# A change to a kernel

A Trainium2 kernel in Tile for eight cores. Each change is traced through the code before it is run; then its result is given, and at the end why.

## The inputs

From the reference program:

~~~python
kernel_name = 'mk_seq_postln_d1_jaxref_r4_8d1ddb'
~~~

The reference program's inputs, by name, type and shape, before any split over the cores:

~~~text
L0_attn_x: bfloat16 [4, 1024, 512]
L0_attn_Wq: bfloat16 [512, 1024]
L0_attn_Wk: bfloat16 [512, 256]
L0_attn_Wv: bfloat16 [512, 256]
L0_attn_Wo: bfloat16 [1024, 512]
L0_attn_lambda_q1: bfloat16 [32]
L0_attn_lambda_k1: bfloat16 [32]
L0_attn_lambda_q2: bfloat16 [32]
L0_attn_lambda_k2: bfloat16 [32]
L0_attn_gn_w: bfloat16 [1024]
L0_attn_gn_b: bfloat16 [1024]
L0_ffn_W_up: bfloat16 [2048, 512]
L0_ffn_W_gate: bfloat16 [2048, 512]
L0_ffn_W_down: bfloat16 [512, 2048]
~~~

## The kernel

This version passes the check below. Parts that the changes do not touch are left out, as marked.

~~~python
import math
import ml_dtypes
import numpy as np
import concourse.bass as bass
import concourse.tile as tile
from concourse import mybir
BF = mybir.dt.bfloat16
F32 = mybir.dt.float32
I32 = mybir.dt.int32
ACT = mybir.ActivationFunctionType
ALU = mybir.AluOpType
AX = mybir.AxisListType
ENG = mybir.EngineType
GROUP = [list(range(8))]
T = 1024
SCALE = 1.0 / math.sqrt(32.0)
# ... lines 17 to 31 left out
def _tables():
# ... lines 33 to 36 left out
    rot = np.zeros((128, 128), np.float32)
    for p in range(0, 128, 2):
        rot[p + 1, p] = -1.0
        rot[p, p + 1] = 1.0
    ident = np.eye(128, dtype=np.float32)
# ... lines 42 to 47 stand in the diff
    out = outs[0]
    cossin_np, rotid_np, blk_np = _tables()
    cs_d = nc.inline_tensor(cossin_np, name="cs_tab")
    ri_d = nc.inline_tensor(rotid_np, name="ri_tab")
    bo_d = nc.inline_tensor(blk_np, name="bo_tab")
    with (
# ... lines 54 to 64 stand in the diff
        rotid = cp.tile([128, 256], BF, name="rotid")
        rot = rotid[:, 0:128]
        ident = rotid[:, 128:256]
        wk1 = cp.tile([128, 4, 64], BF, name="wk1")
        wq = cp.tile([128, 4, 256], BF, name="wq")
# ... lines 70 to 76 left out
        gnwb = cp.tile([128, 2, 2], BF, name="gnwb")
        bones = cp.tile([128, 128], F32, name="bones")
        wo = cp.tile([128, 8, 512], BF, name="wo")
        xres = cp.tile([128, 4, 512], BF, name="xres")
# ... lines 81 to 91 left out
        for n, k in enumerate(("q1", "k1", "q2", "k2")):
            nc.sync.dma_start(out=lam4[:, n, :], in_=ins["L0_attn_lambda_" + k][None, :].to_broadcast([128, 32]))
# ... lines 94 to 98 left out
        nc.sync.dma_start(out=gnwb[:, 0, :], in_=ins["L0_attn_gn_w"][:].rearrange("(b p) -> p b", p=128))
        nc.sync.dma_start(out=gnwb[:, 1, :], in_=ins["L0_attn_gn_b"][:].rearrange("(b p) -> p b", p=128))
        nc.sync.dma_start(out=bones[:], in_=bo_d[:, :])
        nc.sync.dma_start(out=wo[:], in_=ins["L0_attn_Wo"][:, :].rearrange("(k p) d -> p k d", p=128))
        nc.sync.dma_start(out=xres[:], in_=x[:, bass.ds(pid * 128, 128), :].rearrange("b p d -> p b d"))
        warm = cp.tile([128, 512], BF, name="warm")
        nc.vector.memset(warm[:], 0.0)
        vaug = [cp.tile([128, 8, 65], BF, name=f"va{b}") for b in range(2)]
        neghalf = cp.tile([128, 2], F32, name="neghalf")
        nc.gpsimd.memset(neghalf[:], -0.5)
        for b in range(2):
            nc.gpsimd.memset(vaug[b][:, :, 64:65], 1.0)
        onesf = cp.tile([128, 128], F32, name="onesf")
        nc.gpsimd.memset(onesf[:], 1.0 / (2048 * 512))
        tri = cp.tile([128, 128], BF, name="tri")
        nc.gpsimd.memset(tri[:], 1.0)
        nc.gpsimd.affine_select(out=tri[:], in_=tri[:], pattern=[[1, 128]], compare_op=ALU.is_ge, fill=0.0, base=0, channel_multiplier=-1)
        one1 = cp.tile([128, 1], F32, name="one1")
        nc.gpsimd.memset(one1[:], 1.0)
# ... lines 118 to 126 stand in the diff
                self.b = b
                self.xT = bp.tile([128, 4, T], BF, tag="big", name=f"xT{b}")
                self.state = {}
            def xpose(self, n, act=False):
                b = self.b
                pt = psM.tile([128, 2, 4, 128], BF, tag="m", name=f"pt{b}_{n}")
# ... lines 133 to 140 left out
            def proj(self, h, blk, dense=False):
                b = self.b
                if dense:
                    pp = psS.tile([128, 2, 512], F32, tag="S", name=f"pp{b}{h}{blk}")
                    dst, rdst = pp[:, 0, :], pp[:, 1, :]
                else:
                    pp = psM.tile([128, 512], F32, tag="m", name=f"pp{b}{h}{blk}")
# ... lines 148 to 151 left out
                def evac():
                    qs = wp.tile([128, 512], BF, tag="qs", bufs=3, name=f"qs{b}{h}{blk}")
                    nc.scalar.copy(out=qs[:], in_=dst)
                    t1 = wp.tile([128, 512], BF, tag="t1", name=f"t1{b}{h}{blk}")
                    eng = nc.vector if dense else nc.gpsimd
                    eng.tensor_tensor(out=t1[:], in0=qs[:], in1=cs[:, 0, h * 512 : h * 512 + 512], op=ALU.mult)
                    self.state[h, blk] = (qs, t1, rdst)
                if dense:
                    evac()
                else:
                    return evac
            def rope(self, h, blk):
                b, qr = self.b, qk[self.b]
                qs, t1, pr = self.state.pop((h, blk))
                if pr is None:
                    prt = psM.tile([128, 512], F32, tag="m", name=f"pr{b}{h}{blk}")
                    pr = prt[:]
                nc.tensor.matmul(pr, lhsT=rot, rhs=qs[:], start=True, stop=True)
                t2 = wp.tile([128, 512], BF, tag="t2", name=f"t2{b}{h}{blk}")
                nc.vector.tensor_tensor(out=t2[:], in0=pr, in1=cs[:, 1, h * 512 : h * 512 + 512], op=ALU.mult)
                nc.vector.tensor_tensor(out=qr[:, blk, h * 512 : (h + 1) * 512], in0=t1[:], in1=t2[:], op=ALU.add)
            def vproj(self, h):
                b = self.b
                pv = psM.tile([128, 4, 64], F32, tag="m", name=f"pv{b}{h}")
                for n in range(4):
                    for k in range(4):
                        nc.tensor.matmul(pv[:, n, :], lhsT=self.xT[:, k, (4 * h + n) * 128 : (4 * h + n + 1) * 128], rhs=wv[:, k, :], start=(n == 0 and k == 0), stop=(k == 3), skip_group_check=True)
                nc.vector.tensor_copy(out=vaug[b][:, 4 * h : 4 * h + 4, 0:64], in_=pv[:])
# ... lines 180 to 189 left out
            def dense(self):
                self.xpose(0)
                self.xpose(2, act=True)
                self.proj(0, 2, True)
                self.proj(0, 0, True)
                self.rope(0, 2)
                self.xpose(4)
                self.proj(0, 1, True)
                self.rope(0, 0)
                self.xpose(6, act=True)
                self.vproj(0)
                self.rope(0, 1)
                self.proj(1, 2, True)
                self.proj(1, 0, True)
                self.rope(1, 2)
                if self.b == 0:
                    ternary_abs(0)
                self.proj(1, 1, True)
                self.rope(1, 0)
                if self.b == 0:
                    ternary_abs(1)
                self.vproj(1)
                self.rope(1, 1)
                if self.b == 0:
                    ternary_abs(2)
            def half_units(self, h):
                u = [lambda n=n: self.xpose(4 * h + 2 * n) for n in range(2)]
                u.append(lambda: self.proj(h, 2))
                u.append(lambda: self.vproj(h))
                u.append(lambda: self.rope(h, 2))
                u.append(lambda: self.proj(h, 0))
                u.append(lambda: self.rope(h, 0))
                u.append(lambda: self.proj(h, 1))
                u.append(lambda: self.rope(h, 1))
                return u
        W = {}
        W["part"] = cp.tile([128, 3], F32, name="wpart")
        def ternary_abs(n):
            nc.scalar.activation(out=wnat[:, 3, :], in_=wnat[:, n, :], func=ACT.Abs, accum_out=W["part"][:, n : n + 1])
        def ternary_gather():
            allp = cp.tile([128, 8, 3], F32, name="allp")
            with tc.collective(replica_groups=GROUP, shared_outs=[allp[:]], sems=1) as cc:
                (s0,) = cc.sems
                inc = cc.remote_dma_broadcast_einops(allp[:], W["part"][:], remote_sem=s0, repeat="R p f -> S p R f")
                cc.wait_inc(s0, inc, acquire=[allp[:]])
            W["allp"] = allp
        def ternary_scale():
            tot = cp.tile([128, 3], F32, name="wtot")
            nc.vector.tensor_reduce(out=tot[:], in_=W["allp"][:].rearrange("p r f -> p f r"), axis=AX.X, op=ALU.add)
            pw = psM.tile([128, 512], F32, tag="m", name="pw")
            nc.tensor.matmul(pw[:, 0:3], lhsT=onesf[:], rhs=tot[:], start=True, stop=True)
            sc = cp.tile([128, 3], F32, name="wsc")
            nc.vector.tensor_scalar(out=sc[:], in0=pw[:, 0:3], scalar1=1e-8, scalar2=None, op0=ALU.add)
            th = cp.tile([128, 2, 3], F32, name="wth")
            nc.vector.tensor_scalar(out=th[:, 0, :], in0=sc[:], scalar1=0.5, scalar2=None, op0=ALU.mult)
            nc.vector.tensor_scalar(out=th[:, 1, :], in0=sc[:], scalar1=-0.5, scalar2=None, op0=ALU.mult)
            ssum = cp.tile([128, 1], F32, name="ssum")
            nc.vector.tensor_tensor(out=ssum[:], in0=sc[:, 1:2], in1=sc[:, 2:3], op=ALU.mult)
            nc.vector.tensor_tensor(out=ssum[:], in0=ssum[:], in1=th[:, 0, 0:1], op=ALU.mult)
            W["th"], W["ssum"] = th, ssum
            W["wsend"] = bp.tile([128, 3072], BF, tag="big", name="wsend")
        def ternary_quant(n, half):
            sl = slice(half * 512, half * 512 + 512)
            w, c, th = wnat[:, n, sl], wnat[:, 3, sl], W["th"]
            nc.vector.tensor_scalar(out=c, in0=w, scalar1=th[:, 0, n : n + 1], scalar2=None, op0=ALU.is_gt)
            nc.vector.tensor_scalar(out=w, in0=w, scalar1=th[:, 1, n : n + 1], scalar2=-1.0, op0=ALU.is_ge, op1=ALU.add)
            nc.gpsimd.tensor_tensor(out=w, in0=w, in1=c, op=ALU.add)
        def ternary_pose(n):
            tq = wnat[:, n, :]
            na, nb = (2, 4) if n < 2 else (4, 2)
            ws = W["wsend"][:, n * 1024 : (n + 1) * 1024].rearrange("p (k a c) -> p a k c", k=nb, a=na)
            pt = psM.tile([128, na, nb, 128], BF, tag="m", name=f"wtp{n}")
            for i in range(na):
                for k in range(nb):
                    s = (i * nb + k) * 128
                    nc.tensor.transpose(pt[:, i, k, :], tq[:, s : s + 128], ident)
            nc.vector.tensor_copy(out=ws, in_=pt[:])
        def ternary_send():
            wall = cp.tile([128, 8, 3072], BF, name="wall")
            with tc.collective(replica_groups=GROUP, shared_outs=[wall[:]], sems=1) as cc:
                (s0,) = cc.sems
                inc = cc.remote_dma_broadcast_einops(wall[:], W["wsend"][:], remote_sem=s0, repeat="R p f -> S p R f")
# ... lines 272 to 301 stand in the diff
                    )
            Stile[u] = S
        post = []
        def flush():
# ... lines 306 to 343 stand in the diff
            nc.vector.tensor_copy(out=ac[:], in_=acc[:])
            nc.vector.reciprocal(out=rl, in_=ac[:, :, 64])
            cf = wp.tile([128, 4], F32, tag="cf", name=f"cf{b}{i}{blk}")
            nc.vector.tensor_tensor(out=cf[:], in0=rl, in1=lamrow[:], op=ALU.mult)
            nrm = wp.tile([128, 2, 2, 64], F32, tag="nrm", name=f"nrm{b}{i}{blk}")
            nc.gpsimd.tensor_tensor(out=nrm[:].rearrange("p a m f -> p (a m) f"), in0=ac[:, :, 0:64], in1=cf[:, :, None].to_broadcast([128, 4, 64]), op=ALU.mult)
            nc.gpsimd.tensor_tensor(out=O[:, blk, :].rearrange("p (a f) -> p a f", a=2), in0=nrm[:, :, 0, :], in1=nrm[:, :, 1, :], op=ALU.add)
        def transpose_O(b, i):
            O, OT = Os.pop((b, i)), OTs[b]
            po = psM.tile([128, 2, 128], BF, tag="m", name=f"po{b}{i}")
            for blk in range(2):
# ... lines 355 to 364 stand in the diff
            nc.vector.tensor_reduce(out=ext[:, 0:1], in_=flat, axis=AX.X, op=ALU.min)
            nc.vector.tensor_reduce(out=ext[:, 1:2], in_=flat, axis=AX.X, op=ALU.max)
            tot = cp.tile([128, 1], F32, name=f"rsum{b}")
            nc.vector.tensor_reduce(out=tot[:], in_=flat, axis=AX.X, op=ALU.add)
            bad = cp.tile([128, 1], F32, name=f"bad{b}")
            nc.vector.tensor_scalar(out=bad[:], in0=ext[:, 0:1], scalar1=RL_LO, scalar2=None, op0=ALU.is_ge)
            nc.vector.scalar_tensor_tensor(out=bad[:], in0=ext[:, 1:2], scalar=RL_HI, in1=bad[:], op0=ALU.is_le, op1=ALU.mult)
            nc.vector.scalar_tensor_tensor(out=bad[:], in0=tot[:], scalar=64 * RL_HI, in1=bad[:], op0=ALU.is_le, op1=ALU.mult)
            nc.vector.tensor_scalar(out=bad[:], in0=bad[:], scalar1=-1.0, scalar2=1.0, op0=ALU.mult, op1=ALU.add)
            W["bad", b] = bad
        def guard_flag(b):
            bad = W["bad", b]
            pb = psM.tile([1, 1], F32, tag="m", name=f"pb{b}")
            nc.tensor.matmul(pb[:], lhsT=bad[:], rhs=one1[:], start=True, stop=True)
            flag = cp.tile([1, 1], I32, name=f"flag{b}")
            nc.vector.tensor_copy(out=flag[:], in_=pb[:])
            W["flag", b] = flag
        def guard(b):
            flag = W["flag", b]
            rv = nc.values_load(flag[0:1, 0:1], skip_runtime_bounds_check_because="only compared with zero")
            with tc.If(rv > 0):
                exact_attention(b)
        def exact_attention(b):
            qr, va, OT = qk[b], vaug[b], OTs[b]
            qflat = qr[:].rearrange("p c t -> p (c t)")
            OTflat = OT[:].rearrange("p c t -> p (c t)")
# ... lines 391 to 393 left out
            mx = wp.tile([128, 1], F32, tag="xm", bufs=1, name=f"xm{b}")
            rl = wp.tile([128, 4], F32, tag="xrl", bufs=1, name=f"xrl{b}")
            nrm = wp.tile([128, 2, 2, 64], F32, tag="xn", bufs=1, name=f"xn{b}")
            O = wp.tile([128, 128], BF, tag="xO", bufs=1, name=f"xO{b}")
            qsel = wp.tile([128, 128], BF, tag="xq", bufs=1, name=f"xq{b}")
            nc.gpsimd.memset(msk[:], 0.0)
# ... lines 400 to 406 stand in the diff
                        for h in range(2):
                            Sx = psM.tile([128, 512], F32, tag="m", name=f"xS{b}{rg}{h}")
                            nc.tensor.matmul(Sx[:], lhsT=qsel[ps, :], rhs=qr[ps, 2, h * 512 : (h + 1) * 512], start=True, stop=True)
                            nc.vector.tensor_tensor(out=sx[:, h * 512 : (h + 1) * 512], in0=Sx[:], in1=msk[:, bass.ds(T - i * 128 + h * 512, 512)], op=ALU.add)
                        nc.vector.tensor_reduce(out=mx[:], in_=sx[:], axis=AX.X, op=ALU.max)
                        nc.vector.tensor_scalar(out=sx[:], in0=sx[:], scalar1=mx[:, 0:1], scalar2=None, op0=ALU.subtract)
                        nc.scalar.activation(out=xe[:, 0, :], in_=sx[:], func=ACT.Exp, scale=SCALE)
                        pt = psM.tile([128, 8, 128], BF, tag="m", name=f"xp{b}{rg}")
# ... lines 415 to 417 left out
                        for j in range(8):
                            nc.tensor.matmul(acc[:, rg, :], lhsT=xe[:, 1, j * 128 : (j + 1) * 128], rhs=va[:, j, :], start=(rg == 0 and j == 0), stop=(j == 7), skip_group_check=True)
                    nc.vector.reciprocal(out=rl[:], in_=acc[:, :, 64])
                    nc.vector.tensor_tensor(out=nrm[:].rearrange("p a m f -> p (a m) f"), in0=acc[:, :, 0:64], in1=rl[:, :, None].to_broadcast([128, 4, 64]), op=ALU.mult)
                    nc.vector.scalar_tensor_tensor(
# ... lines 423 to 434 stand in the diff
                nc.vector.bn_aggr(out=mv[:, blk, :], in_=bst[b][:, blk, :, :].rearrange("p a b -> p (a b)"))
            sq = cp.tile([128, 2, 1], F32, name=f"sq{b}")
            nc.vector.tensor_tensor(out=sq[:], in0=mv[:, :, 0:1], in1=mv[:, :, 0:1], op=ALU.mult)
            nc.vector.tensor_tensor(out=mv[:, :, 1:2], in0=mv[:, :, 1:2], in1=sq[:], op=ALU.add)
            W["mv", b] = mv
        def group_norm_b(b):
            mv, OT = W["mv", b], OTs[b]
            pg = psM.tile([128, 512], F32, tag="m", name=f"pg{b}")
# ... lines 443 to 446 left out
            nc.vector.tensor_tensor(out=gv[:], in0=gs[:, :, 0], in1=gs[:, :, 0], op=ALU.mult)
            nc.vector.tensor_tensor(out=gv[:], in0=gs[:, :, 1], in1=gv[:], op=ALU.subtract)
            nc.vector.tensor_scalar(out=gv[:], in0=gv[:], scalar1=1e-5, scalar2=None, op0=ALU.add)
            nc.gpsimd.tensor_tensor(out=gv[:], in0=gv[:], in1=neghalf[:], op=ALU.pow)
            ga = cp.tile([128, 2], F32, name=f"ga{b}")
            nc.vector.tensor_tensor(out=ga[:], in0=gv[:], in1=gn08[:, 0, :], op=ALU.mult)
            gc = cp.tile([128, 2], F32, name=f"gc{b}")
            nc.vector.tensor_tensor(out=gc[:], in0=gs[:, :, 0], in1=ga[:], op=ALU.mult)
            nc.vector.tensor_tensor(out=gc[:], in0=gn08[:, 1, :], in1=gc[:], op=ALU.subtract)
            snd = bp.tile([128, 8, 256], BF, tag="snd", bufs=1, name=f"snd{b}")
            for blk in range(2):
                nc.vector.tensor_scalar(
                    out=snd[:, :, blk * 128 : (blk + 1) * 128],
                    in0=OT[:, blk, :].rearrange("p (r t) -> p r t", r=8),
                    scalar1=ga[:, blk : blk + 1], scalar2=gc[:, blk : blk + 1], op0=ALU.mult, op1=ALU.add,
                )
            W["snd", b] = snd
        def norm_send(b):
            snd = W["snd", b]
            rcv = cp.tile([128, 8, 256], BF, name=f"rcv{b}")
            col = tc.collective(replica_groups=GROUP, shared_outs=[rcv[:]], sems=1)
            cc = col.__enter__()
            (s0,) = cc.sems
            inc = cc.remote_dma_broadcast_einops(rcv[:], snd[:], remote_sem=s0, rearrange="R p S f -> S p R f")
            rcvs[b] = rcv
            def arrive():
                cc.wait_inc(s0, inc, acquire=[rcv[:]])
                col.__exit__(None, None, None)
            return arrive
        rcvs = {}
        def layernorm(u, o, nm):
            st = wp.tile([128, 6], F32, tag="lnst", name=f"lnst{nm}")
            nc.vector.bn_stats(out=st[:], in_=u)
            mv = wp.tile([128, 2], F32, tag="lnmv", name=f"lnmv{nm}")
            nc.vector.bn_aggr(out=mv[:], in_=st[:])
            rs = wp.tile([128, 1], F32, tag="lnrs", name=f"lnrs{nm}")
            nc.vector.tensor_scalar(out=rs[:], in0=mv[:, 1:2], scalar1=1e-5, scalar2=None, op0=ALU.add)
            nc.gpsimd.tensor_tensor(out=rs[:], in0=rs[:], in1=neghalf[:, 0:1], op=ALU.pow)
            return lambda: nc.vector.tensor_scalar(out=o, in0=u, scalar1=mv[:, 0:1], scalar2=rs[:, 0:1], op0=ALU.subtract, op1=ALU.mult)
        class Ffn:
            def __init__(self, b):
                self.b = b
                self.x1 = cp.tile([128, 2, 512], BF, name=f"x1{b}")
                self.x1T = cp.tile([128, 4, 256], BF, name=f"x1T{b}")
# ... lines 491 to 508 stand in the diff
                b = self.b
                pt = psM.tile([128, 4, 128], BF, tag="m", name=f"px{b}{g}")
# ... lines 511 to 559 stand in the diff
                cc = col.__enter__()
                (s0,) = cc.sems
                inc = cc.remote_dma_broadcast_einops(oall[:], self.y2[:, g, :], remote_sem=s0, repeat="R p f -> S p R f")
                def store():
                    cc.wait_inc(s0, inc, acquire=[oall[:]])
# ... lines 565 to 573 stand in the diff
        nlam = cp.tile([128, 1], F32, name="nlam")
        lamrow = cp.tile([128, 4], F32, name="lamrow")
        gn08 = cp.tile([128, 2, 2], F32, name="gn08")
        def lambdas():
            nc.vector.tensor_tensor(out=lprod[:], in0=lam4[:, 0:4:2, :], in1=lam4[:, 1:4:2, :], op=ALU.mult)
            nc.vector.tensor_reduce(out=lsum[:], in_=lprod[:], axis=AX.X, op=ALU.add)
            nc.scalar.activation(out=lexp[:], in_=lsum[:], func=ACT.Exp)
            nc.vector.tensor_tensor(out=nlam[:], in0=lexp[:, 1:2], in1=lexp[:, 0:1], op=ALU.subtract)
            nc.vector.tensor_scalar(out=nlam[:], in0=nlam[:], scalar1=-0.2, scalar2=None, op0=ALU.add)
            nc.vector.memset(lamrow[:], 1.0)
            nc.vector.tensor_copy(out=lamrow[:, 1:4:2], in_=nlam[:].to_broadcast([128, 2]))
        ffn0, ffn1 = Ffn(0), Ffn(1)
# ... lines 586 to 695 stand in the diff
~~~

## The check

Each version is built for the chip and then run in the instruction-level simulator with its race detector on. The run must end, and the outputs must be finite and agree with the reference within bounds. A version can fail by a data race, a semaphore race, a deadlock, NaN or inf, wrong values, a read of memory that it has not written, or a refusal by the build. The simulator fills memory that was never written with NaN and refuses most reads of bytes that still belong to an earlier tile. Tile gives a tile its slot at its first write; tiles of one tag take their slots in the order in which the code first writes them, while other ready work may be reordered; a deadlock over slots is found when the kernel is built. The race detector takes semaphore waits and drains, with what follows from them, as order. Queue order serves between TensorE's matmuls and transposes, except in the row-tile case below; on another engine it does not order a compute instruction's write after an earlier compute instruction's read, whatever the distance. It also counts as data races, when nothing orders them, two engines on one PSUM bank and 32-partition quadrant, reads included; two matmuls from different row tiles of one tiling mode into one bank and quadrant; and two Pool instructions in which different Q7 cores both read or both write the same 16 partitions, the cores being counted from each operand's start partition. A wait on an engine's compute instruction covers its earlier compute instructions. Most reads of SBUF or PSUM bytes last written under another tensor's name are refused, padding included.

## Change 1, to the kernel above

~~~diff
--- before.py
+++ after.py
@@ -42,6 +42,21 @@
     blk = np.kron(np.eye(2), np.ones((64, 64))).astype(np.float32) / 64.0
     bf = ml_dtypes.bfloat16
     return cossin.astype(bf), np.concatenate([rot, ident], axis=1).astype(bf), blk
+class Slots:
+    def tile(self, *a, **k):
+        return self.pool.tile(*a, **k)
+class Two:
+    def __init__(self, pool):
+        self.pool, self.order, self.held = pool, ["m0", "m1"], set()
+    def tile(self, shape, dtype, tag=None, name=None, hold=False):
+        free = [t for t in self.order if t not in self.held]
+        t = free[0]
+        self.order.remove(t)
+        self.order.append(t)
+        if hold:
+            self.held.add(t)
+            self.last = t
+        return self.pool.tile(shape, dtype, tag=t, name=name)
 def kernel(tc, ins, outs):
     nc = tc.nc
     x = ins["L0_attn_x"]
@@ -54,11 +69,12 @@
         tc.tile_pool(name="const", bufs=1) as cp,
         tc.tile_pool(name="big", bufs=5) as bp,
         tc.tile_pool(name="work", bufs=2) as wp,
-        tc.tile_pool(name="psS", bufs=3, space=bass.MemoryType.PSUM) as psS,
-        tc.tile_pool(name="psM", bufs=2, space=bass.MemoryType.PSUM) as psM,
+        tc.tile_pool(name="psM", bufs=1, space=bass.MemoryType.PSUM) as psM_,
         tc.manual_schedule(engines={ENG.PE, ENG.Activation, ENG.Pool, ENG.DVE}),
     ):
         pid = nc.sync.partition_id()
+        psS = Slots()
+        psM = Two(psM_)
         xt = [bp.tile([128, 8, 512], BF, tag="big", name=f"x{b}") for b in range(2)]
         xsrc = [x[bass.ds((pid // 4) * 2 + b, 1), :, :].rearrange("o (n p) d -> p (o n) d", p=128) for b in range(2)]
         cs_src = cs_d[:, :].rearrange("p (c t) -> p c t", c=2)
@@ -118,9 +134,6 @@
         wk = cp.tile([128, 4, 2, 64], BF, name="wk")
         for c in range(2):
             nc.vector.tensor_copy(out=wk[:, :, c, :], in_=wk1[:])
-        pwarm = psS.tile([128, 2, 512], F32, tag="S", name="pwarm")
-        for n in range(10):
-            nc.tensor.matmul(pwarm[:, n % 2, :], lhsT=warm[:, 0:128], rhs=warm[:], start=True, stop=True)
         qk = [cp.tile([128, 3, T], BF, name=f"qr{b}") for b in range(2)]
         class Project:
             def __init__(self, b):
@@ -272,30 +285,28 @@
                 cc.wait_inc(s0, inc, acquire=[wall[:]])
             W["wall"] = wall
         OTs = [bp.tile([128, 2, T], BF, tag="OT", bufs=2, name=f"OT{b}") for b in range(2)]
-        bst = [cp.tile([128, 2, 2, 6], F32, name=f"bst{b}") for b in range(2)]
+        bst = [cp.tile([128, 2, 4, 6], F32, name=f"bst{b}") for b in range(2)]
         rls = [cp.tile([128, 16, 4], F32, name=f"rl{b}") for b in range(2)]
         Os = {}
         seen = [set(), set()]
-        steps = []
+        quads = []
         for b in range(2):
-            for i in range(8):
+            for i in range(7, 3, -1):
                 for blk in range(2):
-                    for j0 in range(0, i + 1, 4):
-                        steps.append((b, i, blk, j0, min(4, i + 1 - j0)))
+                    for ii in (i, 7 - i):
+                        quads += [(b, ii, blk, j) for j in range(ii + 1)]
+        steps = [quads[n : n + 3] for n in range(0, len(quads), 3)]
         NS = len(steps)
+        HALF = NS // 2
         Stile, etile, accs = {}, {}, {}
-        def scores(u, warmup=False):
-            b, i, blk, j0, n = steps[u]
-            qr = qk[b]
-            S = [psS.tile([128, 2, 512], F32, tag="S", name=f"S{u}_{p}") for p in range(2)]
-            if warmup:
-                nc.tensor.matmul(S[0][:, 0, :], lhsT=warm[:, 0:128], rhs=warm[:], start=True, stop=True)
-            for jj in range(n):
-                j = j0 + jj
+        def scores(u):
+            S = psS.tile([128, 3, 4, 128], F32, tag="S", name=f"S{u}")
+            for q, (b, i, blk, j) in enumerate(steps[u]):
+                qr = qk[b]
                 for rg in range(4):
                     ps = slice(rg * 32, rg * 32 + 32)
                     nc.tensor.matmul(
-                        S[rg // 2][:, rg % 2, jj * 128 : (jj + 1) * 128],
+                        S[:, q, rg, :],
                         lhsT=qr[ps, 2, j * 128 : (j + 1) * 128],
                         rhs=qr[ps, blk, i * 128 : (i + 1) * 128],
                         start=True, stop=True, skip_group_check=True,
@@ -306,38 +317,32 @@
             while post:
                 post.pop(0)()
         def exps(u):
-            b, i, blk, j0, n = steps[u]
-            e = wp.tile([128, 4, 512], BF, tag="e", bufs=5, name=f"e{u}")
-            for p in range(2):
-                nc.scalar.activation(out=e[:, 2 * p : 2 * p + 2, 0 : n * 128], in_=Stile[u][p][:, :, 0 : n * 128], func=ACT.Exp, scale=SCALE)
-                flush()
+            e = wp.tile([128, 3, 4, 128], BF, tag="e", bufs=5, name=f"e{u}")
+            nc.scalar.activation(out=e[:].rearrange("p q m t -> p (q m t)"), in_=Stile.pop(u)[:].rearrange("p q m t -> p (q m t)"), func=ACT.Exp, scale=SCALE)
+            flush()
             etile[u] = e
         def mask(u):
-            b, i, blk, j0, n = steps[u]
-            if j0 + n == i + 1:
-                dg = etile[u][:, :, (n - 1) * 128 : n * 128]
-                nc.vector.tensor_tensor(out=dg, in0=dg, in1=tri[:, None, :].to_broadcast([128, 4, 128]), op=ALU.mult)
+            for q, (b, i, blk, j) in enumerate(steps[u]):
+                if j == i:
+                    dg = etile[u][:, q, :, :]
+                    nc.vector.tensor_tensor(out=dg, in0=dg, in1=tri[:, None, :].to_broadcast([128, 4, 128]), op=ALU.mult)
         def av(u):
-            b, i, blk, j0, n = steps[u]
-            if j0 == 0:
-                accs[b, i, blk] = psM.tile([128, 4, 65], F32, tag="m", name=f"acc{b}{i}{blk}")
-            acc = accs[b, i, blk]
             e = etile.pop(u)
-            for jj in range(n):
+            for q, (b, i, blk, j) in enumerate(steps[u]):
+                if j == 0:
+                    accs[b, i, blk] = psM.tile([128, 4, 65], F32, hold=True, name=f"acc{b}{i}{blk}")
+                acc = accs[b, i, blk]
                 for m in range(4):
                     nc.tensor.matmul(
-                        acc[:, m, :],
-                        lhsT=e[:, m, jj * 128 : (jj + 1) * 128],
-                        rhs=vaug[b][:, j0 + jj, :],
-                        start=(j0 == 0 and jj == 0 and m == 0),
-                        stop=(j0 + jj == i),
-                        skip_group_check=True,
+                        acc[:, m, :], lhsT=e[:, q, m, :], rhs=vaug[b][:, j, :],
+                        start=(j == 0 and m == 0), stop=(j == i), skip_group_check=True,
                     )
-            if j0 + n == i + 1:
-                finish_block(b, i, blk, acc)
+                if j == i:
+                    psM.held.clear()
+                    finish_block(b, i, blk, acc)
         def finish_block(b, i, blk, acc):
             if blk == 0:
-                Os[b, i] = wp.tile([128, 2, 128], BF, tag="O", bufs=3, name=f"O{b}{i}")
+                Os[b, i] = wp.tile([128, 2, 128], BF, tag="O", bufs=4, name=f"O{b}{i}")
             O = Os[b, i]
             rl = rls[b][:, 2 * i + blk, :]
             ac = wp.tile([128, 4, 65], F32, tag="ac", bufs=4, name=f"ac{b}{i}{blk}")
@@ -355,10 +360,10 @@
                 nc.tensor.transpose(po[:, blk, :], O[:, blk, :], ident)
             nc.vector.tensor_copy(out=OT[:, :, i * 128 : (i + 1) * 128], in_=po[:])
             seen[b].add(i)
-            q = i // 4
-            if all(4 * q + r in seen[b] for r in range(4)):
+            q = i // 2
+            if 2 * q in seen[b] and 2 * q + 1 in seen[b]:
                 for blk in range(2):
-                    nc.vector.bn_stats(out=bst[b][:, blk, q, :], in_=OT[:, blk, q * 512 : (q + 1) * 512])
+                    nc.vector.bn_stats(out=bst[b][:, blk, q, :], in_=OT[:, blk, q * 256 : (q + 1) * 256])
         def guard_check(b):
             ext = cp.tile([128, 2], F32, name=f"ext{b}")
             flat = rls[b][:].rearrange("p a m -> p (a m)")
@@ -400,7 +405,7 @@
             nc.gpsimd.affine_select(out=msk[:], in_=msk[:], pattern=[[-1, 2 * T]], compare_op=ALU.is_ge, fill=-3.0e38, base=T, channel_multiplier=1)
             with tc.For_i(0, 2) as blk:
                 with tc.For_i(0, 8) as i:
-                    acc = psM.tile([128, 4, 65], F32, tag="m", name=f"xacc{b}")
+                    acc = psM.tile([128, 4, 65], F32, hold=True, name=f"xacc{b}")
                     nc.vector.tensor_copy(out=qsel[:], in_=qflat[:, bass.ds(blk * T + i * 128, 128)])
                     for rg in range(4):
                         ps = slice(rg * 32, rg * 32 + 32)
@@ -423,12 +428,13 @@
                         out=O[:].rearrange("p (a f) -> p a f", a=2),
                         in0=nrm[:, :, 1, :], scalar=nlam[:, 0:1], in1=nrm[:, :, 0, :], op0=ALU.mult, op1=ALU.add,
                     )
+                    psM.held.clear()
                     po = psM.tile([128, 128], BF, tag="m", name=f"xpo{b}")
                     nc.tensor.transpose(po[:], O[:], ident)
                     nc.vector.tensor_copy(out=OTflat[:, bass.ds(blk * T + i * 128, 128)], in_=po[:])
-            for q in range(2):
+            for q in range(4):
                 for blk in range(2):
-                    nc.vector.bn_stats(out=bst[b][:, blk, q, :], in_=OT[:, blk, q * 512 : (q + 1) * 512])
+                    nc.vector.bn_stats(out=bst[b][:, blk, q, :], in_=OT[:, blk, q * 256 : (q + 1) * 256])
         def group_norm_a(b):
             mv = cp.tile([128, 2, 2], F32, name=f"mv{b}")
             for blk in range(2):
@@ -491,18 +497,15 @@
                 self.hid = None
                 self.y2 = cp.tile([128, 2, 512], BF, name=f"y2{b}")
                 self.oall = {}
-            def wo_half(self, g, half):
+            def wo(self, g):
                 b, rcv = self.b, rcvs[self.b]
-                W["open"] = half == 0
-                if half == 0:
-                    self.py = psM.tile([128, 512], F32, tag="m", name=f"py{b}{g}")
-                for k in range(4 * half, 4 * half + 4):
+                py = psM.tile([128, 512], F32, tag="m", name=f"py{b}{g}")
+                for k in range(8):
                     s, blk = g * 4 + k // 2, k % 2
-                    nc.tensor.matmul(self.py[:], lhsT=rcv[:, s, blk * 128 : (blk + 1) * 128], rhs=wo[:, k, :], start=(k == 0), stop=(k == 7))
-                if half == 1:
-                    u = wp.tile([128, 512], F32, tag="u", name=f"u{b}{g}")
-                    nc.vector.tensor_tensor(out=u[:], in0=self.py[:], in1=xres[:, 2 * g + b, :], op=ALU.add)
-                    self.ln = layernorm(u[:], self.x1[:, g, :], f"a{b}{g}")
+                    nc.tensor.matmul(py[:], lhsT=rcv[:, s, blk * 128 : (blk + 1) * 128], rhs=wo[:, k, :], start=(k == 0), stop=(k == 7))
+                u = wp.tile([128, 512], F32, tag="u", name=f"u{b}{g}")
+                nc.vector.tensor_tensor(out=u[:], in0=py[:], in1=xres[:, 2 * g + b, :], op=ALU.add)
+                self.ln = layernorm(u[:], self.x1[:, g, :], f"a{b}{g}")
             def norm(self):
                 self.ln()
             def pose(self, g):
@@ -511,49 +514,32 @@
                 for k in range(4):
                     nc.tensor.transpose(pt[:, k, :], self.x1[:, g, k * 128 : (k + 1) * 128], ident)
                 nc.vector.tensor_copy(out=self.x1T[:, :, g * 128 : (g + 1) * 128], in_=pt[:])
-            def expert(self, r, eb, dense):
+            def expert(self, r):
                 b, wall, th_ = self.b, W["wall"], W["th"]
                 if self.hid is None:
                     self.hid = bp.tile([128, 16, 256], BF, tag="big", name=f"hid{b}")
-                nb = 2 if dense else 1
-                N = nb * 256
-                if dense:
-                    pu = psS.tile([128, 2, 512], F32, tag="S", name=f"pu{b}{r}")
-                else:
-                    pu = psM.tile([128, 2, 256], F32, tag="m", name=f"pu{b}{r}{eb}")
+                pu = psS.tile([128, 2, 512], F32, tag="S", name=f"pu{b}{r}")
                 for w in range(2):
-                    for q in range(nb):
+                    for q in range(2):
                         for k in range(4):
-                            o = w * 1024 + k * 256 + (eb + q) * 128
+                            o = w * 1024 + k * 256 + q * 128
                             nc.tensor.matmul(
                                 pu[:, w, q * 256 : (q + 1) * 256], lhsT=wall[:, r, o : o + 128], rhs=self.x1T[:, k, :],
-                                start=(k == 0 and (dense or w == 0) and (q == 0)), stop=(k == 3), skip_group_check=True,
+                                start=(k == 0 and q == 0), stop=(k == 3), skip_group_check=True,
                             )
-                def evac():
-                    th = wp.tile([128, 512], F32, tag="th", name=f"th{b}{r}{eb}")
-                    nc.scalar.activation(out=th[:, 0:N], in_=pu[:, 0, :], func=ACT.Tanh, scale=th_[:, 0, 0:1])
-                    ug = wp.tile([128, 512], F32, tag="ug", name=f"ug{b}{r}{eb}")
-                    if dense:
-                        nc.vector.scalar_tensor_tensor(out=ug[:, 0:N], in0=th[:, 0:N], scalar=1.0, in1=pu[:, 0, :], op0=ALU.add, op1=ALU.mult)
-                        nc.vector.tensor_tensor(out=self.hid[:, 2 * r + eb : 2 * r + eb + nb, :].rearrange("p a t -> p (a t)"), in0=ug[:, 0:N], in1=pu[:, 1, :], op=ALU.mult)
-                    else:
-                        nc.vector.tensor_copy(out=ug[:, N:2 * N], in_=pu[:, 1, :])
-                        nc.vector.scalar_tensor_tensor(out=ug[:, 0:N], in0=th[:, 0:N], scalar=1.0, in1=pu[:, 0, :], op0=ALU.add, op1=ALU.mult)
-                        nc.vector.tensor_tensor(out=self.hid[:, 2 * r + eb, :], in0=ug[:, 0:N], in1=ug[:, N:2 * N], op=ALU.mult)
-                if dense:
-                    evac()
-                else:
-                    return evac
-            def down(self, g, quarter):
+                th = wp.tile([128, 512], F32, tag="th", name=f"th{b}{r}")
+                nc.scalar.activation(out=th[:], in_=pu[:, 0, :], func=ACT.Tanh, scale=th_[:, 0, 0:1])
+                ug = wp.tile([128, 512], F32, tag="ug", name=f"ug{b}{r}")
+                nc.vector.scalar_tensor_tensor(out=ug[:], in0=th[:], scalar=1.0, in1=pu[:, 0, :], op0=ALU.add, op1=ALU.mult)
+                nc.vector.tensor_tensor(out=self.hid[:, 2 * r : 2 * r + 2, :].rearrange("p a t -> p (a t)"), in0=ug[:], in1=pu[:, 1, :], op=ALU.mult)
+            def down(self, g):
                 b, wall = self.b, W["wall"]
-                if quarter == 0:
-                    self.pd = psM.tile([128, 512], F32, tag="m", name=f"pd{b}{g}")
-                for k in range(4 * quarter, 4 * quarter + 4):
+                self.pd = psM.tile([128, 512], F32, tag="m", name=f"pd{b}{g}")
+                for k in range(16):
                     nc.tensor.matmul(self.pd[:], lhsT=self.hid[:, k, g * 128 : (g + 1) * 128], rhs=wall[:, k // 2, 2048 + (k % 2) * 512 : 2048 + (k % 2) * 512 + 512], start=(k == 0), stop=(k == 15))
-                if quarter == 3:
-                    z = wp.tile([128, 512], F32, tag="u", name=f"z{b}{g}")
-                    nc.vector.scalar_tensor_tensor(out=z[:], in0=self.pd[:], scalar=W["ssum"][:, 0:1], in1=self.x1[:, g, :], op0=ALU.mult, op1=ALU.add)
-                    layernorm(z[:], self.y2[:, g, :], f"b{b}{g}")()
+                z = wp.tile([128, 512], F32, tag="u", name=f"z{b}{g}")
+                nc.vector.scalar_tensor_tensor(out=z[:], in0=self.pd[:], scalar=W["ssum"][:, 0:1], in1=self.x1[:, g, :], op0=ALU.mult, op1=ALU.add)
+                layernorm(z[:], self.y2[:, g, :], f"b{b}{g}")()
             def gather_out(self, g):
                 oall = bp.tile([128, 8, 512], BF, tag="big", name=f"oall{self.b}{g}")
                 col = tc.collective(replica_groups=GROUP, shared_outs=[oall[:]], sems=1)
@@ -565,9 +551,13 @@
                     col.__exit__(None, None, None)
                     nc.sync.dma_start(out=out[2 * g + self.b, :, :].rearrange("(r p) d -> p r d", p=128), in_=oall[:])
                 return store
-        P0, P1 = Project(0), Project(1)
-        P0.dense()
-        P1.dense()
+        with tc.tile_pool(name="psA", bufs=3, space=bass.MemoryType.PSUM) as psS.pool:
+            pwarm = psS.tile([128, 2, 512], F32, tag="S", name="pwarm")
+            for n in range(10):
+                nc.tensor.matmul(pwarm[:, n % 2, :], lhsT=warm[:, 0:128], rhs=warm[:], start=True, stop=True)
+            P0, P1 = Project(0), Project(1)
+            P0.dense()
+            P1.dense()
         lprod = cp.tile([128, 2, 32], F32, name="lprod")
         lsum = cp.tile([128, 2], F32, name="lsum")
         lexp = cp.tile([128, 2], F32, name="lexp")
@@ -586,110 +576,89 @@
         fill = []
         tern = [(7, ternary_scale)] + [(12 + 3 * n, lambda n=n: ternary_pose(n)) for n in range(3)]
         late = []
-        total = len(fill)
-        cost = [0]
-        for st in steps[:24]:
-            cost.append(cost[-1] + st[4])
-        def run(f):
-            r = f()
-            if r is not None:
-                post.append(r)
+        arrive = [None, None]
+        LAG = 2
+        base = HALF + LAG + 2
         def pop(u):
-            if not W.get("open"):
-                for q in (late, tern):
-                    if q and q[0][0] <= u:
-                        run(q.pop(0)[1])
-                        return True
+            for q in (late, tern):
+                if q and q[0][0] <= u:
+                    q.pop(0)[1]()
+                    return
             if fill:
-                run(fill.pop(0))
-                return True
-            return False
-        def ends_block(st):
-            return st[3] + st[4] == st[1] + 1
-        scores(0)
-        arrive = [None, None]
-        filled = True
-        LAG = 2
-        for u in range(NS + LAG):
-            if u < NS:
-                exps(u)
-                mask(u)
-            if u == 0:
-                lambdas()
-                ternary_gather()
-            if 9 <= u < 15:
-                ternary_quant((u - 9) // 2, (u - 9) % 2)
-            if u == 20:
-                ternary_send()
-            if u == 21:
-                nc.vector.tensor_scalar(out=gn08[:], in0=gnwb[:], scalar1=0.8, scalar2=None, op0=ALU.mult)
-            v = u - LAG
-            if v >= 0:
-                av(v)
-                pb, pi, pblk = steps[v][:3]
-                if pblk == 1 and ends_block(steps[v]):
-                    late.append((u + 2, lambda pb=pb, pi=pi: transpose_O(pb, pi)))
-            if u + 1 < NS:
-                scores(u + 1, not filled)
-            filled = False
-            if u == 28:
-                guard_check(0)
-            if u == 29:
-                guard_flag(0)
-            if u == 30:
-                guard(0)
-                group_norm_a(0)
-            if u == 31:
-                group_norm_b(0)
-            if u == 32:
-                arrive[0] = norm_send(0)
-            if u == 37:
-                arrive[0]()
-                fill += [lambda g=g, h=h: ffn0.wo_half(g, h) for g in range(2) for h in range(2)]
-                fill.insert(3, ffn0.norm)
-                fill += [lambda: ffn0.pose(0), ffn0.norm, lambda: ffn0.pose(1)]
-            if late and late[0][0] <= u and not W.get("open"):
-                pop(u)
-            if u < 24:
-                if tern and tern[0][0] <= u:
-                    filled = pop(u)
-            elif u < NS:
-                filled = pop(u)
-        flush()
-        assert not fill
-        experts = [lambda r=r: ffn0.expert(r, 0, True) for r in range(8)]
-        def more():
-            if experts:
-                experts.pop(0)()
-        more()
-        while late:
-            late.pop(0)[1]()
-        guard_check(1)
-        more()
-        guard_flag(1)
-        guard(1)
-        group_norm_a(1)
-        more()
-        group_norm_b(1)
-        more()
-        arrive[1] = norm_send(1)
-        while experts:
+                fill.pop(0)()
+        with tc.tile_pool(name="psB", bufs=2, space=bass.MemoryType.PSUM) as psS.pool:
+            scores(0)
+            for u in range(NS + LAG):
+                if u < NS:
+                    exps(u)
+                    mask(u)
+                if u == 0:
+                    lambdas()
+                    ternary_gather()
+                if 9 <= u < 15:
+                    ternary_quant((u - 9) // 2, (u - 9) % 2)
+                if u == 20:
+                    ternary_send()
+                if u == 21:
+                    nc.vector.tensor_scalar(out=gn08[:], in0=gnwb[:], scalar1=0.8, scalar2=None, op0=ALU.mult)
+                if u + 1 < NS:
+                    scores(u + 1)
+                v = u - LAG
+                if v >= 0:
+                    av(v)
+                    for pb, pi, pblk, pj in steps[v]:
+                        if pblk == 1 and pj == pi:
+                            late.append((u + 2, lambda pb=pb, pi=pi: transpose_O(pb, pi)))
+                if u == base - 1:
+                    guard_check(0)
+                elif u == base:
+                    guard_flag(0)
+                    guard(0)
+                    group_norm_a(0)
+                elif u == base + 1:
+                    group_norm_b(0)
+                elif u == base + 2:
+                    arrive[0] = norm_send(0)
+                elif u == base + 8:
+                    arrive[0]()
+                    fill += [lambda: ffn0.wo(0), lambda: None, lambda: ffn0.wo(1), ffn0.norm, lambda: None, lambda: ffn0.pose(0), lambda: ffn0.pose(1)]
+                if u < NS:
+                    pop(u)
+            assert not fill
+        with tc.tile_pool(name="psC", bufs=3, space=bass.MemoryType.PSUM) as psS.pool:
+            experts = [lambda r=r: ffn0.expert(r) for r in range(8)]
+            def more():
+                if experts:
+                    experts.pop(0)()
             more()
-        arrive[1]()
-        for g in range(2):
-            for h in range(2):
-                ffn1.wo_half(g, h)
-            ffn1.norm()
-        for g in range(2):
-            for q in range(4):
-                ffn0.down(g, q)
-        ffn1.pose(0)
-        ffn1.pose(1)
-        ffn0.gather_out(0)()
-        ffn0.gather_out(1)()
-        for r in range(8):
-            ffn1.expert(r, 0, True)
-        for g in range(2):
-            for q in range(4):
-                ffn1.down(g, q)
-            ffn1.gather_out(g)()
+            more()
+            while late:
+                late.pop(0)[1]()
+            guard_check(1)
+            more()
+            more()
+            guard_flag(1)
+            more()
+            guard(1)
+            group_norm_a(1)
+            more()
+            group_norm_b(1)
+            more()
+            arrive[1] = norm_send(1)
+            while experts:
+                more()
+            arrive[1]()
+            for g in range(2):
+                ffn1.wo(g)
+                ffn1.norm()
+            ffn0.down(0)
+            ffn1.pose(0)
+            ffn1.pose(1)
+            ffn0.down(1)
+            ffn0.gather_out(0)()
+            ffn0.gather_out(1)()
+            for r in range(8):
+                ffn1.expert(r)
+            for g in range(2):
+                ffn1.down(g)
+                ffn1.gather_out(g)()
~~~

### Trace

1. Hunks in order.
 - New classes `Slots` and `Two`: `Two` hands out PSUM tags m0 and m1, with a `held` set.
 - Pools: `psM_` has bufs=1 and two tags. `psS` becomes a holder whose pool changes by phase.
 - `pwarm` moves into the projection phase.
 - `bst` grows to four groups. `steps` becomes lists of three (b, i, blk, j) entries.
 - `scores` writes one tile `[128, 3, 4, 128]`. `exps`, `mask` and `av` follow that layout.
 - `transpose_O` and `exact_attention` run `bn_stats` over 256 columns. `acc` is held there.
 - `Ffn`: `wo`, `expert` and `down` are merged into whole units.
 - Driver: pools psA (bufs 3), psB (2) and psC (3), a new fill list and new `base` offsets.

2. PSUM space. A tile under m0 or m1 takes at most one bank: `[128, 2, 4, 128]` BF and `[128, 512]` F32 are each 2048 bytes. That makes 2 banks. psA is 3 × 4096 bytes, or 6 banks. psB is 2 × 3·4·128·4 = 2 × 6144 bytes, or 6 banks. psC is 6 banks. Every phase totals 8, so space closes.

3. Does `free[0]` ever meet an empty list? Each (b, i, blk) pair contributes (i+1)+(8-i) = 9 quads, so 72 per batch, 144 in all, NS = 48, HALF = 24 and base = 28. `guard(0)` comes at u = 28, after `av(26)`. Quads 72 to 80 are block (1,7,0) with 8 entries and (1,0,0) with one, and they fill steps 24, 25 and 26 exactly. The last is j == i, so `psM.held.clear()` has run. `exact_attention` then holds one tag, and Sx and pt share the other, each consumed before the next is written. `po` comes after its own clear. The list is never empty.

4. Batch 0 statistics before `group_norm_a(0)` at u = 28. Block (0,4,1) ends at quad 67, step 22, handled at u = 24 and queued for 26. Block (0,3,1) ends at quad 71, step 23, u = 25, queued for 27. The pops at 26 and 27 write `OT` and the last `bst` groups ahead of u = 28. This closes.

5. `scores(u)`, first trip, u = 0: the entries are (0,7,0,0), (0,7,0,1) and (0,7,0,2). For each q the loop runs rg = 0 to 3 with `ps = slice(rg * 32, rg * 32 + 32)`. The operands `qr[ps, 2, ...]` and `qr[ps, blk, ...]` start at partitions 0, 32, 64 and 96, which gives four row tiles of the 32-row mode.
 The output is now `S[:, q, rg, :]`. Its byte offset in the tile is q·2048 + rg·512. A slot starts on a bank, so for q = 0 the four outputs occupy bytes 0–511, 512–1023, 1024–1535 and 1536–2047 of one 2 KiB bank, across all 128 partitions.
 The old output was `S[rg // 2][:, rg % 2, jj * 128 : (jj + 1) * 128]`, with two tiles of `[128, 2, 512]` F32. There rg = 0, 1, 2 and 3 fell on four separate banks. The new layout swaps the two roles: the bank follows q rather than rg.

6. Does anything order these four matmuls? No instruction of another engine stands between rg = 0 and rg = 1. Both write the same tile, with disjoint columns. The Trainium skill's PSUM page says different row tiles may not access one bank at the same time, that software must keep them apart, and that two such TensorE writes into one bank × quadrant raise `PSUM_COLLISION` or give silently wrong sums. Tile gives two TensorE instructions queue order only, and names row tiles as the case where that is not enough. The check excludes row tiles from queue order too. The suspicion therefore follows through to a data race, in the very first `scores(0)` and in every later step.

7. `start=True` on all four clears the bits of the shared bank. Each output is a single matmul with no later accumulation, so clearing alone would lose no data. That side closes.

8. `exps`: one activation of 1536 contiguous elements over three banks of the tile it pops. `e` has the same shape, `[128, 3, 4, 128]`, and `mask` and `av` index it as q, m, t. Indices agree. `av` contracts over all 128 partitions of `e`, a single row tile, so its four groups in one bank are not affected by step 6.

9. `flush` finds `post` empty on every call, since nothing appends to it. Harmless.

10. Fill at u = 36: `wo(0)`, nothing, `wo(1)`, `ffn0.norm`, nothing, `pose(0)`, `pose(1)`. `wo` ends with `self.ln = layernorm(u[:], self.x1[:, g, :], ...)`, and `layernorm` returns a lambda that alone writes `o`. Is each lambda called? `wo(1)` replaces `self.ln` before the only `norm`, so just `x1[:, 1, :]` is written. `pose(0)` then transposes `self.x1[:, 0, ...]` of `ffn0`, which no instruction wrote. The old list called `norm` twice, once per g. For `ffn1` the new loop calls `ffn1.norm()` after each `wo`, so only batch 0 is hit. This is a second fault: a read of never-written memory, and NaN after it.

11. Does `assert not fill` hold? Batch 1 transposes become ready at 33, 33, 39, 39, 44 and 45, so they take 39, 40, 44 and 45 within 36–47. Fill gets 36, 37, 38, 41, 42, 43 and 46, seven pops for seven entries. It holds.

12. `expert` and `down` in psC: `pu` is two banks, with bank w shared by q = 0 and q = 1 and one start at k = 0, q = 0. All contract over 128 partitions, so queue order serves. `down` closes its tile at once.

13. Ranking. The row-tile collision of steps 5 and 6 occurs on the first score matmuls and does not depend on schedule. The unwritten `x1[:, 0, :]` of step 10 is equally certain but is reached only after u = 36. The forecast is a data race in PSUM: four row tiles writing one bank.

Verdict before the run: it fails with a data race (chance of passing: 2 in 100).

### Result

The version failed with a data race.

~~~text
concourse.bass_interp.WorkerRaceCondition: Worker process crashed during simulation: 1 (exit code 1), 2 (exit code 1), 3 (exit code 1), 4 (exit code 1), 5 (exit code 1), 6 (exit code 1), 7 (exit code 1), 8 (exit code 1)
Worker 1 raised bass_rust.PsumBankConflict: PSUM bank conflict (core 0): PE WRITE(S0_519) and the earlier PE WRITE(S0_519) both use PSUM bank 2, partitions 0-31, and nothing orders them: the earlier instruction is PE instruction #398 and engine PE is only synchronized with PE instructions through #396. PSUM collision: two Tensor Engine matmuls from different row tiles (stationary operands at SBUF partitions 0 and 32, tiling mode 32x128) write the same PSUM bank quadrant (partitions 0-127 and 0-127) without ordering. The PE array runs different row tiles of one tiling mode concurrently; on trn2 [cut]
Prior Instruction I-520 :  PE Matmult wait:S[DVE_88]>=46 out=[dt.float32@S0_519_set:[[1536, 128], [1, 128]]] in=[dt.bfloat16@qr0_167_set+896:[[3072, 32], [1, 128]], dt.bfloat16@qr0_167_set+2048:[[3072, 32], [1, 128]]] start_tensor_calc=True stop_tensor_calc=True tile_size=(32, 128) tile_position=(0, 0) ldweights=False  layer=timed_kernel
Current Instruction I-521 :  PE Matmult out=[dt.float32@S0_519_set+128:[[1536, 128], [1, 128]]] in=[dt.bfloat16@qr0_167_set+99200:[[3072, 32], [1, 128]], dt.bfloat16@qr0_167_set+100352:[[3072, 32], [1, 128]]] start_tensor_calc=True stop_tensor_calc=True tile_size=(32, 128) tile_position=(32, 0) ldweights=False  layer=timed_kernel
Prior Instruction Traceback:
File "kernel.py", line 590, in kernel
scores(0)
File "kernel.py", line 308, in scores
nc.tensor.matmul(
~~~

## Trying a fix

Steps 5 and 6 found this: in `S0_519`, instructions I-520 and I-521, tile positions (0, 0) and (32, 0), share PSUM bank 2 unordered. Three banks cannot separate four row tiles; here each `rg` gets its own. Step 10's missing `norm` is mended too.

~~~diff
--- before.py
+++ after.py
@@ -301,5 +301,5 @@
         Stile, etile, accs = {}, {}, {}
         def scores(u):
-            S = psS.tile([128, 3, 4, 128], F32, tag="S", name=f"S{u}")
+            S = [psS.tile([128, 2, 512], F32, tag="S", name=f"S{u}_{p}") for p in range(2)]
             for q, (b, i, blk, j) in enumerate(steps[u]):
                 qr = qk[b]
@@ -307,5 +307,5 @@
                     ps = slice(rg * 32, rg * 32 + 32)
                     nc.tensor.matmul(
-                        S[:, q, rg, :],
+                        S[rg // 2][:, rg % 2, q * 128 : (q + 1) * 128],
                         lhsT=qr[ps, 2, j * 128 : (j + 1) * 128],
                         rhs=qr[ps, blk, i * 128 : (i + 1) * 128],
@@ -318,6 +318,8 @@
                 post.pop(0)()
         def exps(u):
-            e = wp.tile([128, 3, 4, 128], BF, tag="e", bufs=5, name=f"e{u}")
-            nc.scalar.activation(out=e[:].rearrange("p q m t -> p (q m t)"), in_=Stile.pop(u)[:].rearrange("p q m t -> p (q m t)"), func=ACT.Exp, scale=SCALE)
+            e = wp.tile([128, 4, 384], BF, tag="e", bufs=5, name=f"e{u}")
+            S = Stile.pop(u)
+            for p in range(2):
+                nc.scalar.activation(out=e[:, 2 * p : 2 * p + 2, :], in_=S[p][:, :, 0:384], func=ACT.Exp, scale=SCALE)
             flush()
             etile[u] = e
@@ -325,5 +327,5 @@
             for q, (b, i, blk, j) in enumerate(steps[u]):
                 if j == i:
-                    dg = etile[u][:, q, :, :]
+                    dg = etile[u][:, :, q * 128 : (q + 1) * 128]
                     nc.vector.tensor_tensor(out=dg, in0=dg, in1=tri[:, None, :].to_broadcast([128, 4, 128]), op=ALU.mult)
         def av(u):
@@ -335,5 +337,5 @@
                 for m in range(4):
                     nc.tensor.matmul(
-                        acc[:, m, :], lhsT=e[:, q, m, :], rhs=vaug[b][:, j, :],
+                        acc[:, m, :], lhsT=e[:, m, q * 128 : (q + 1) * 128], rhs=vaug[b][:, j, :],
                         start=(j == 0 and m == 0), stop=(j == i), skip_group_check=True,
                     )
@@ -587,5 +589,5 @@
             if fill:
                 fill.pop(0)()
-        with tc.tile_pool(name="psB", bufs=2, space=bass.MemoryType.PSUM) as psS.pool:
+        with tc.tile_pool(name="psB", bufs=3, space=bass.MemoryType.PSUM) as psS.pool:
             scores(0)
             for u in range(NS + LAG):
@@ -622,5 +624,5 @@
                 elif u == base + 8:
                     arrive[0]()
-                    fill += [lambda: ffn0.wo(0), lambda: None, lambda: ffn0.wo(1), ffn0.norm, lambda: None, lambda: ffn0.pose(0), lambda: ffn0.pose(1)]
+                    fill += [lambda: ffn0.wo(0), ffn0.norm, lambda: ffn0.wo(1), ffn0.norm, lambda: None, lambda: ffn0.pose(0), lambda: ffn0.pose(1)]
                 if u < NS:
                     pop(u)
~~~

Two tiles of two banks give each `rg` a bank of its own, and a slot is rewritten only after its exponential has read it. Three slots of 4096 bytes plus `m0` and `m1` still fill eight banks. The second tile of `scores(u + 1)` needs a slot freed by `exps(u)`, which stands earlier. Fill keeps seven entries and writes both halves of `x1`. The remaining risk is a fault in the later phases, which the early stop left unexercised. Chance of passing: 77 in 100.

The patched version passed the check.

The run confirms the patched layout under the check, though not on a chip. The collision is cured, with no order added between row tiles. Given up are the single activation per step and a whole spare score buffer: the second tile of `scores(u + 1)` waits for the first activation of `exps(u)`. The added `ffn0.norm` was not tested alone. "Three banks cannot separate four row tiles" holds only while one step carries all four `rg`.

## Why change 1 failed

Queue order does not separate two TensorE writes from different row tiles of one tiling mode in one bank and quadrant: the check says so, as does the Trainium skill's PSUM page. Before the change, `S[rg // 2][:, rg % 2, ...]` gave each `rg` its own bank.

The second fault has a plain rule: a deferred write happens only if its lambda is called before it is replaced.

A chip would be harmed by the collision: the PSUM page measured error 1004 at four or more fp32 columns per matmul, and these write 128.

The trace in hindsight. Steps 5 and 6 decided it, and step 13 ranked it first rightly.

The count in step 11 holds: blocks (1,7,1) and (1,0,1) end at quads 88 and 89, step 29, ready at u = 33. (1,6,1) and (1,1,1) end at 105 and 107, step 35, ready at 39. (1,5,1) ends at 122, step 40, ready at 44; (1,2,1) at 125, step 41, ready at 45. The patched version keeps these steps and seven fill entries, and its run passed `assert not fill`.

The second fault, step 10, was not reached in the failing run. The patched version lacks it: its fill calls `ffn0.norm` after each `wo`. No run shows what that fault does alone.

To carry over. When a score or PSUM layout is re-indexed and its matmuls run on different row tiles of one tiling mode, compute the byte offset and the partitions of each row tile's output and check that no two row tiles write one 2 KiB bank and 32-partition quadrant unordered.
